# A change to a kernel

A Trainium2 kernel in raw Bass. Each change is traced through the code before it is run; then its result is given, and at the end why.

## The inputs

From the reference program:

~~~python
kernel_name = 'mk_adaln_d1_jaxref_r4_c55e5d'
_drawn_inputs = setup_inputs
def setup_inputs(seed: int=0):
    np.random.seed(seed)
    _w = jnp.asarray
    def _L0_attn_setup():
        import jax, jax.numpy as jnp
        import numpy as np
        B, T = (4, 512)
        D_MODEL = 256
        N_HEADS = 8
        HEAD_DIM = 64
        KV_LRANK = 64
        def _orthogonalize_per_head(w):
            chunks = w.reshape(N_HEADS, HEAD_DIM, D_MODEL)
            def ns(m):
                A = m @ m.T
                Bm = 1.5 * jnp.eye(HEAD_DIM, dtype=m.dtype) - 0.5 * A
                return Bm @ m
            return jax.vmap(ns)(chunks).reshape(w.shape)
        key = jax.random.key(seed)
        ks = jax.random.split(key, 6)
        def lin(k, out_dim, in_dim):
            bound = 1.0 / np.sqrt(in_dim)
            return jax.random.uniform(k, (out_dim, in_dim), jnp.float32, -bound, bound)
        Wq = _orthogonalize_per_head(lin(ks[0], N_HEADS * HEAD_DIM, D_MODEL))
        return {'x': jax.random.normal(ks[1], (B, T, D_MODEL), jnp.float32), 'Wq': Wq, 'Wkv_down': lin(ks[2], KV_LRANK, D_MODEL), 'Wk_up': lin(ks[3], N_HEADS * HEAD_DIM, KV_LRANK), 'Wv_up': lin(ks[4], N_HEADS * HEAD_DIM, KV_LRANK), 'Wo': lin(ks[5], D_MODEL, N_HEADS * HEAD_DIM)}
    _L0_attn_in = _L0_attn_setup()
    def _L0_ffn_setup():
        import jax, jax.numpy as jnp
        import numpy as np
        R = 64
        key = jax.random.key(seed)
        k1, k2, k3 = jax.random.split(key, 3)
        B, S, D_IN, D_OUT = (8, 1024, 256, 256)
        x = jax.random.normal(k1, (B, S, D_IN), dtype=jnp.float32)
        weight = jax.random.normal(k2, (D_OUT, D_IN), dtype=jnp.float32) * (1.0 / np.sqrt(D_IN))
        disha = jax.random.normal(k3, (R, D_OUT), dtype=jnp.float32) * 0.01
        return {'x': x, 'weight': weight, 'disha': disha}
    _L0_ffn_in = _L0_ffn_setup()
    _L0_c = _w((lambda *s: np.random.randn(*s).astype(np.float32) * 0.05)(16, 256))
    _L0_wmod = _w((lambda *s: np.random.randn(*s).astype(np.float32) * 0.05)(256, 6 * 256) * 256 ** (-0.5))
    _d = {'L0_attn_x': _L0_attn_in['x'], 'L0_attn_Wq': _L0_attn_in['Wq'], 'L0_attn_Wkv_down': _L0_attn_in['Wkv_down'], 'L0_attn_Wk_up': _L0_attn_in['Wk_up'], 'L0_attn_Wv_up': _L0_attn_in['Wv_up'], 'L0_attn_Wo': _L0_attn_in['Wo'], 'L0_ffn_weight': _L0_ffn_in['weight'], 'L0_ffn_disha': _L0_ffn_in['disha'], 'L0_c': _L0_c, 'L0_wmod': _L0_wmod}
    _x0 = _d['L0_attn_x']
    _d['L0_attn_x'] = jax.random.normal(jax.random.fold_in(jax.random.key(seed), 1), (16, 1024, 256), dtype=_x0.dtype)
    del _x0
    return _d
def setup_inputs(seed=0):
    import zlib
    import numpy as np
    out = dict(_drawn_inputs(seed))
    spreads = {}
    factors = {'L0_attn_Wq': 8.0,
     'L0_attn_Wkv_down': 8.0,
     'L0_attn_Wk_up': 8.0,
     'L0_attn_Wv_up': 8.0,
     'L0_attn_Wo': 8.0,
     'L0_ffn_weight': 5.997,
     'L0_ffn_disha': 37.496}
    for name, (base, spread) in spreads.items():
        noise = np.random.default_rng([zlib.crc32(name.encode()), seed]).standard_normal(out[name].shape)
        drawn = base * np.exp(spread * noise) if base else spread * noise
        out[name] = jnp.asarray(drawn.astype(out[name].dtype))
    for name, factor in factors.items():
        out[name] = (out[name] * factor).astype(out[name].dtype)
    return out
~~~

## The kernel

This version passes the check below. Parts that the changes do not touch are left out, as marked.

~~~python
from contextlib import ExitStack
import concourse.bass as bass
from concourse import mybir
P = 128
ALU = mybir.AluOpType
ACT = mybir.ActivationFunctionType
AX_X = mybir.AxisListType.X
F32 = mybir.dt.float32
F32R = mybir.dt.float32r
B, T, D = 16, 1024, 256
H, HD, R = 8, 64, 64
PAIRS = H // 2
HALF = T // 2
NT = T // P
NF = D // P
STEPS = H * NT
SCALE = float(HD) ** -0.5
EPS = 1e-5
GATE_FLOOR = 0.25
CHUNKS = 4
CT = NT // CHUNKS
RING = 4
ADDS = NT - 1
GROUPS = STEPS // NT
CUTS = 4
CUT = HALF // CUTS
MIX_LAG = CUTS + 1
MIXED = 2
MAX_LAG = 48
STATS_STEPS = (2, 2, 3, 4, 8, 8, 9, 9)
APPLY_STEPS = (6, 10)
GATE_STEPS = ((1, 13), (3, 16), (7, 17))
def step_of(kind, i):
    return {
        "norm_t": (11, 13, 14, 15)[i % 4],
        "latent": 15 + 2 * i,
        "values_t": 21 + i,
        "query": NT * (i + 2) + 2,
        "max_row": STEPS - 4 + NT * i,
        "denominator": NT * (i + 1) + 2,
        "mixed_hi": 18 + NT * i,
        "mixed_lo": 18 + NT * i,
        "out_proj": 25 + NT * i,
        "norm2_t": 30 + NT * i,
        "h2_split": 31 + NT * i,
        "ffn": 32 + NT * i,
    }[kind]
LAST = {
    "mixed_hi": (8, 8, 9, 10),
    "mixed_lo": (8, 8, 10, 11),
    "out_proj": (8, 9, 11, 14),
    "norm2_t": (10, 13, 16, 18),
    "h2_split": (11, 14, 16, 18),
    "ffn": (12, 15, 17, 19),
}
BANK_A = {"norm_t": (2 * NF, 1), "values_t": (2, 1), "max_row": (GROUPS, 1), "denominator": (GROUPS, 0), "norm2_t": (CHUNKS, -1)}
BANK_B = {"latent": (2, 1), "query": (2 * PAIRS, 1), "out_proj": (CHUNKS, -1), "ffn": (CHUNKS, -1)}
class Count:
    def __init__(self, i, per, base):
        self.i, self.per, self.base = i, per, base
    def __add__(self, k):
        if isinstance(k, Count):
            return Count(self.i, self.per + k.per, self.base + k.base)
        return Count(self.i, self.per, self.base + k)
    def __sub__(self, k):
        return self + -k
    def __mul__(self, k):
        return Count(self.i, self.per * k, self.base * k)
    __radd__, __rmul__ = __add__, __mul__
    def value(self):
        return self.i * self.per + self.base
def value(n):
    return n.value() if isinstance(n, Count) else n
class Slot:
    def __init__(self, c, par, has_n=True, has_c=True, has_o=True):
        self.c, self.n, self.o = c, c + 1, c - 1
        self.par = par
        self.has_n, self.has_c, self.has_o = has_n, has_c, has_o
        self.lists = [self._pieces(x) for x in (BANK_A, BANK_B)]
    def _batch(self, which):
        return {1: (self.n, self.has_n), 0: (self.c, self.has_c), -1: (self.o, self.has_o)}[which]
    def step(self, kind, i):
        if kind in LAST and not self.has_c:
            return LAST[kind][i]
        return step_of(kind, i)
    def _pieces(self, bank):
        found = []
        for rank, (kind, (count, which)) in enumerate(bank.items()):
            for i in range(count):
                s = self.step(kind, i)
                w = which
                if s >= STEPS:
                    s, w = s - STEPS, which - 1
                batch, there = self._batch(w)
                if there:
                    found.append((s, rank, kind, i, w))
        return sorted(found)
    def at(self, s):
        return [(kind, i, bank, self._batch(w)[0], w) for bank, pieces in enumerate(self.lists)
                for (t, _, kind, i, w) in pieces if t == s]
    def before(self, bank):
        if isinstance(self.c, int):
            return sum(len(flagged(c).lists[bank]) for c in range(-1, self.c))
        return (self.c - 1) * len(self.lists[bank]) + flagged(1).before(bank)
    def through(self, bank, kind, i):
        names = [(k, j) for (_, _, k, j, _) in self.lists[bank]]
        return self.before(bank) + names.index((kind, i))
    def max_bank(self, m, ps_max, ps_scores):
        return ps_scores if not self.has_c and self.has_n and m % 2 else ps_max
    def max_item(self, s):
        if s >= MAX_LAG:
            return (self.n, s - MAX_LAG) if self.has_n else None
        return (self.c, STEPS - MAX_LAG + s) if self.has_c else None
def flagged(c):
    return Slot(c, c % 2, has_n=c + 1 < B, has_c=0 <= c < B, has_o=c > 0)
def first(z):
    return isinstance(z.n, int) and z.n == 0
def run_slots(eng, body):
    body(flagged(-1))
    body(flagged(0))
    with eng.Fori(0, (B - 2) // 2) as i:
        for u in range(2):
            body(Slot(Count(i, 2, 1 + u), (1 + u) % 2))
    body(flagged(B - 1))
    body(flagged(B))
def need(eng, sem, count):
    if isinstance(count, Count):
        assert count.base > 0, "a wait inside the loop is against zero at first"
    if isinstance(count, Count) or count > 0:
        eng.wait_ge(sem, value(count))
def need_alone(eng, sem, count):
    need(eng, sem, count)
    eng.nop(nofuse=True)
def adaln_block(nc, x, wq, wkv_down, wk_up, wv_up, wo, weight, disha, c, wmod, out):
    gates_dram = nc.dram_tensor("gates_scratch", [B, 2 * D], F32, kind="Internal").ap()
    with ExitStack() as ctx:
        def sb(name, shape, dt=F32):
            return ctx.enter_context(nc.sbuf_tensor(name, shape, dt))
        def psum(name, shape):
            return ctx.enter_context(nc.psum_tensor(name, shape, F32))
        def sem(name):
            return ctx.enter_context(nc.semaphore(name))
# ... lines 143 to 180 left out
        prob_sum = [sb(f"prob_sum{i}", [P, T]) for i in range(2)]
        recip = sb("recip", [P, HALF])
        prob_total = recip
        mixed = [sb(f"mixed{i}", [P, PAIRS, T]) for i in range(2)]
        mixed_hi = sb("mixed_hi", [P, PAIRS, CT * P], F32R)
# ... lines 186 to 211 left out
        def mixed_parts(z, i):
            if not z.has_c and i % 2:
                return [query_m[:, j, :].rearrange("p (k n) -> p k n", k=PAIRS) for j in range(2)]
            return mixed_hi[:, :, :], mixed_lo[:, :, :]
        def group_queries(g):
            p, half = divmod(g, 2)
            return query[:, 2 * p:2 * p + 2, half * HALF:(half + 1) * HALF]
        def normed2(z, g):
            if not z.has_c and g % 2:
                return values[0][:, :, :].rearrange("p k n -> p (k n)").rearrange("p (j d) -> p j d", j=CT)
            return x_norm2[:, :, :]
# ... lines 223 to 247 left out
        a_full, b_full = full
        a_drained = sem("a_drained")
        b_drained = sem("b_drained")
        h_hi_done = sem("h_hi_done")
# ... lines 252 to 266 left out
        recips_done = sem("recips_done")
# ... lines 268 to 279 left out
        def _(sp):
# ... lines 281 to 295 left out
            def slot(z):
                for s in range(STEPS):
                    if s == 0 and z.has_n:
                        if not first(z):
                            need_alone(sp, a_full, z.before(0))
                            sp.dma_start(x_in[:, :, :], x_v[value(z.n)]).then_inc(x_loaded, 16)
                        else:
                            sp.wait_ge(gate_steps, 3 + CHUNKS)
                            for g in range(CHUNKS):
                                j, cols = g // 2, slice(g % 2 * P, (g % 2 + 1) * P)
                                sp.dma_start(gates_dram[:, g * P:(g + 1) * P], s_gate[g][:, j, cols]).then_inc(out_stored[g], 16)
                            for g in range(CHUNKS):
                                sp.wait_ge(out_stored[g], 16)
                    if s == 1 and z.has_o:
                        need_alone(sp, b_drained, z.before(1))
                        sp.dma_start(gates[:, :, :].rearrange("p k d -> p (k d)"),
                                     gates_dram[bass.ds(value(z.o), 1), :].partition_broadcast(P)).then_inc(gates_loaded, 16)
                        for g in range(CHUNKS):
                            need_alone(sp, out_stored[g], 16 * (z.o + 1))
                            sp.dma_start(x_mid[g][:, :, :], x_v[value(z.o)][:, g * CT:(g + 1) * CT, :]).then_inc(x_mid_loaded[g], 16)
                    if z.has_n and s == step_of("latent", 1) + 2:
                        need_alone(sp, b_drained, z.through(1, "latent", 1) + 1)
                        sp.dma_start(key_lo[1 - z.par][P - 1:P, :].bitcast(F32), ones_row[:, :].bitcast(F32)).then_inc(key_row_set, 16)
                    for j in range(GROUPS):
                        copy, row = STEPS + NT * (j - 1) + 1, step_of("max_row", j) + 1
                        late = row >= STEPS
                        b, there = (z.c, z.has_c) if late else (z.n, z.has_n)
                        if s == copy % STEPS and there:
                            need_alone(sp, scores_ready, 2 * NT * (GROUPS * b + j - 1))
                            if j == 0:
                                need_alone(sp, b_drained, z.through(1, "query", 1) + 1)
                            elif j == 6:
                                need_alone(sp, b_drained, z.through(1, "query", 7) + 1)
                            elif j in (2, 4):
                                need_alone(sp, b_drained, z.before(1))
                            sp.dma_start(query_m[:, j % 2, :].rearrange("p (h n) -> p h n", h=2).bitcast(F32),
                                         group_queries(j).bitcast(F32)).then_inc(query_m_copied, 16)
                        if s == row % STEPS and there:
                            need_alone(sp, a_drained, z.through(0, "max_row", j) + 1)
                            need_alone(sp, query_m_copied, 16 * (GROUPS * b + j + 1))
                            need_alone(sp, max_row_set, 16 * (GROUPS * b + j))
                            sp.dma_start(query_m[P - 1:P, j % 2, :].bitcast(F32),
                                         max_row[j % 2][:, :].bitcast(F32)).then_inc(max_row_set, 16)
                    for g in range(CHUNKS):
                        if z.has_o and s == z.step("ffn", g) + 1:
                            need_alone(sp, b_drained, z.through(1, "ffn", g) + 1)
                            sp.dma_start(out_v[value(z.o)][:, g * CT:(g + 1) * CT, :], x_mid[g][:, :, :]).then_inc(out_stored[g], 16)
            run_slots(sp, slot)
# ... lines 344 to 346 left out
        def _(pe):
# ... lines 348 to 351 left out
            for f in range(NF):
                for h in range(H):
                    rows = slice((h % 2) * HD, (h % 2) * HD + HD)
                    last = nc.tensor.matmul(fold_out[2 * f + h % 2][:, (h // 2) * R:(h // 2 + 1) * R],
                                            s_wq[rows, h // 2, f * P:(f + 1) * P], s_wk[rows, h // 2, :],
# ... lines 357 to 373 left out
            for h in range(H):
                rows = slice((h % 2) * HD, (h % 2) * HD + HD)
                bank = fold_out[2 * (h % 2) + h // 4]
                p = h // 2
                nc.tensor.matmul(bank[(h % 2) * R:(h % 2) * R + R, (p % 2) * D:(p % 2 + 1) * D],
                                 s_wv[rows, p, :], s_wo_t[rows, p, :], start=True, stop=True)
            for k in range(NF):
# ... lines 381 to 391 left out
            pe.wait_ge(gate_steps, 2)
            def project(side, rows, cols):
                products = [(w, h, f) for f in range(NF) for w, h in ((w_in_hi, h_hi), (w_in_hi, h_lo), (w_in_lo, h_hi))]
                for j, (w, h, f) in enumerate(products):
                    last = nc.tensor.matmul(side[:, :], w[:, f, rows], h[:, f, cols],
                                            start=(j == 0), stop=(j == len(products) - 1))
                return last
            def mix(z, s):
                g, k = divmod(s, NT)
                par = z.par
                if k == 0:
                    need(pe, group_mixed, GROUPS * z.c + g - 1)
                for j in range(2):
                    last = nc.tensor.matmul(ps_mix[g % 2][j * R:j * R + R, :], values[par][:, k, :],
                                     probs[:, s % RING, j * HALF:(j + 1) * HALF],
                                     start=(k == 0), stop=(k == NT - 1))
                if k == NT - 1:
                    last.then_inc(group_done, 1)
            def scores(z, s):
                g, k = divmod(s, NT)
                if z.has_c:
                    if k == 0:
                        need(pe, max_row_set, 16 * (GROUPS * z.c + g + 1))
                    if s == 0:
                        need(pe, key_row_set, 16 * (z.c + 1))
                        if isinstance(z.c, int) and z.c == 0:
                            pe.wait_ge(maxima_done, STEPS - MAX_LAG)
                    for j in range(2):
                        need(pe, exps_done, 2 * (STEPS * z.c + s) - 1 + j)
                        nc.tensor.matmul(ps_score[j], key_hi[z.par][:, k * P:(k + 1) * P],
                                         group_queries(g)[:, j, :], start=True, stop=False)
                        nc.tensor.matmul(ps_score[j], key_lo[z.par][:, k * P:(k + 1) * P],
                                         query_m[:, g % 2, j * HALF:(j + 1) * HALF],
                                         start=False, stop=True).then_inc(scores_ready, 1)
            def maximum(z, s):
                item = z.max_item(s)
                if item:
                    b, m = item
                    gm, unit = divmod(m, NT)
                    hm, qt = 2 * (gm // 2) + unit // 4, 4 * (gm % 2) + unit % 4
                    kpar = (1 - z.par) if s >= MAX_LAG else z.par
                    if m % (2 * NT) == 0:
                        made = ("query", gm + 1)
                        here = made in [p[2:4] for p in z.lists[1] if (p[4] == 0) == (s < MAX_LAG)]
                        need(pe, b_drained, z.through(1, *made) + 1 if here else z.before(1))
                    need(pe, maxima_done, STEPS * b + m - (0 if z.has_c else 1))
                    bank = z.max_bank(m, ps_max, ps_scores)
                    for half in range(2):
                        last = nc.tensor.matmul(bank[:, half * HALF:(half + 1) * HALF],
                                                query[:, hm, qt * P:(qt + 1) * P],
                                                key_hi[kpar][:, half * HALF:(half + 1) * HALF],
                                                start=True, stop=True)
                    last.then_inc(max_scores_ready, 1)
            def side_work(z, s, denominators):
                for kind, i, bank, b, w in z.at(s):
                    if (kind == "denominator") != denominators:
                        continue
                    count = z.through(bank, kind, i)
                    side = ps_side[bank]
                    if kind == "norm_t":
                        half, f = divmod(i, NF)
                        t0 = half * NT // 2
                        if f == 0:
                            need(pe, x_normed, NT * b + t0 + NT // 2)
                        need(pe, a_drained, count)
                        for t in range(4):
                            last = nc.tensor.transpose(side[:, t * P:(t + 1) * P],
                                                       x_in[:, t0 + t, f * P:(f + 1) * P], ident[:, :])
                    elif kind == "latent":
# ... lines 461 to 463 left out
                        need(pe, b_drained, count)
                        last = project(side, slice(H * R, H * R + P), slice(i * HALF, (i + 1) * HALF))
                    elif kind == "values_t":
                        if i == 0:
                            need(pe, key_hi_done, 4 * (b + 1))
                        need(pe, a_drained, count)
                        for t in range(4):
                            last = nc.tensor.transpose(side[:, t * P:(t + 1) * P],
                                                       latent_t[:, (4 * i + t) * P:(4 * i + t + 1) * P], ident[:, :])
                    elif kind == "query":
                        need(pe, b_drained, count)
                        p, half = divmod(i, 2)
                        last = project(side, slice(p * P, (p + 1) * P), slice(half * HALF, (half + 1) * HALF))
                    elif kind == "max_row":
                        need(pe, maxima_done, STEPS * b + NT * (i + 1))
                        need(pe, a_drained, count)
                        last = nc.tensor.transpose(side[0:NT, 0:P], neg_max[:, NT * i:NT * (i + 1)], ident[:, :])
                    elif kind == "denominator":
                        need(pe, adds_done, ADDS * (GROUPS * b + i + 1))
                        need(pe, a_drained, count)
                        for j in range(2):
                            last = nc.tensor.matmul(side[j * R:(j + 1) * R, :], ones_cols[:, :],
                                                    prob_sum[i % 2][:, j * HALF:(j + 1) * HALF], start=True, stop=True)
                    elif kind == "out_proj":
                        if i == 0:
                            need(pe, w_out_split, b + 1)
                        need(pe, mixed_split, CHUNKS * b + i + 1)
                        need(pe, b_drained, count)
                        m_hi, m_lo = mixed_parts(z, i)
                        products = [(mp, wp, p) for p in range(PAIRS)
                                    for mp, wp in ((m_hi, w_out_hi), (m_lo, w_out_hi), (m_hi, w_out_lo))]
                        for j in range(CT):
                            for q, (mp, wp, p) in enumerate(products):
                                last = nc.tensor.matmul(side[:, j * D:(j + 1) * D], mp[:, p, j * P:(j + 1) * P],
                                                        wp[:, p, :], start=(q == 0), stop=(q == len(products) - 1))
                    elif kind == "norm2_t":
                        need(pe, x_normed2, NT * b + CT * (i + 1))
                        need(pe, a_drained, count)
                        for f in range(NF):
                            for j in range(CT):
                                last = nc.tensor.transpose(side[:, (f * CT + j) * P:(f * CT + j + 1) * P],
                                                           normed2(z, i)[:, j, f * P:(f + 1) * P], ident[:, :])
                    elif kind == "ffn":
                        need(pe, h2_split, CHUNKS * b + i + 1)
                        if i == 0:
                            need(pe, w_ffn_split, b + 1)
                        need(pe, b_drained, count)
                        products = [(hp, wp, f) for f in range(NF)
                                    for hp, wp in ((h2_hi, w_ffn_hi), (h2_lo, w_ffn_hi), (h2_hi, w_ffn_lo))]
                        for j in range(CT):
                            for q, (hp, wp, f) in enumerate(products):
                                last = nc.tensor.matmul(side[:, j * D:(j + 1) * D], hp[:, f, j * P:(j + 1) * P],
                                                        wp[:, f, :], start=(q == 0), stop=(q == len(products) - 1))
                    last.then_inc(full[bank], 1)
            def mixes(z, s):
                if s == 0 and z.has_o:
                    if not z.has_c:
                        need(pe, exps_done, 2 * STEPS * z.c)
                    zo = Slot(z.o, 1 - z.par)
                    for t in range(STEPS - MIXED, STEPS):
                        mix(zo, t)
                if s > 0 and z.has_c and s % MIXED == 0:
                    if s == MIXED:
                        need(pe, a_drained, values_drained(z))
                    for t in range(s - MIXED, s):
                        mix(z, t)
            def slot(z):
                for s in range(STEPS):
                    scores(z, s)
                    if s % MIXED == 0:
                        mixes(z, s)
                        side_work(z, s, denominators=True)
                    maximum(z, s)
                    side_work(z, s, denominators=False)
            def values_drained(z):
                before = flagged(z.c - 1) if isinstance(z.c, int) else Slot(z.c - 1, 1 - z.par)
                if not isinstance(z.c, int):
                    names = [(kind, i) for (_, _, kind, i, _) in before.lists[0]]
                    return z.before(0) - (len(names) - names.index(("values_t", 1)) - 1)
                return before.through(0, "values_t", 1) + 1
            run_slots(pe, slot)
        @block.scalar
        def _(act):
            act.wait_ge(c_loaded, 32)
            nc.scalar.activation(s_silu[:, 0, :, :], s_c, ACT.Exp, scale=-1.0).then_inc(exp_c_made, 1)
            def split_h2(z, g):
                need(act, a_drained, z.through(0, "norm2_t", g) + 1)
                need(act, b_full, z.through(1, "ffn", g - 1) + 1 if g else z.before(1))
                nc.scalar.activation(h2_hi[:, :, :], h2_t[:, :, :], ACT.Copy).then_inc(h2_hi_done, 1)
            act.wait_ge(fold_a_kept, 8)
            nc.scalar.activation(w_in_hi[:, :, :], s_w_in, ACT.Copy).then_inc(w_hi_done, 1)
            def slot(z):
                for s in range(STEPS):
                    if z.has_c:
                        old = s - RING
                        go, ko = divmod(old, NT)
                        need(act, adds_done, ADDS * (GROUPS * z.c + go) + max(ko, 1))
                        for half in range(2):
                            need(act, scores_ready, 2 * (STEPS * z.c + s) + half + 1)
                            nc.scalar.activation(probs[:, s % RING, half * HALF:(half + 1) * HALF], ps_score[half],
                                                 ACT.Exp, scale=SCALE).then_inc(exps_done, 1)
                    if s == GATE_STEPS[1][z.has_c] and z.has_o:
                        need(act, gated, 2 * (z.o + 1))
                        nc.scalar.activation(w_out_hi[:, :, :], w_out_gated[:, :, :], ACT.Copy).then_inc(w_out_hi_done, 1)
                        nc.scalar.activation(w_ffn_hi[:, :, :], w_ffn_gated, ACT.Copy).then_inc(w_ffn_hi_done, 1)
                    for g in range(CHUNKS):
                        if z.has_o and z.has_c and s == z.step("h2_split", g):
                            split_h2(z, g)
                    for g in range(CHUNKS):
                        if z.has_o and s == z.step("mixed_hi", g):
                            if g == 0:
                                need(act, group_mixed, GROUPS * (z.o + 1))
                            old = g - 1 if z.has_c else g - 2
                            need(act, b_full, z.through(1, "out_proj", old) + 1 if old >= 0 else z.before(1))
                            nc.scalar.activation(mixed_parts(z, g)[0], mixed[1 - z.par][:, :, g * CT * P:(g + 1) * CT * P],
                                                 ACT.Copy).then_inc(mixed_hi_done, 1)
                    for kind, i, bank, b, w in z.at(s):
                        count = z.through(bank, kind, i)
                        if kind == "query":
                            need(act, b_full, count + 1)
# ... lines 584 to 587 left out
                        elif kind == "latent":
                            need(act, b_full, count + 1)
                            cols = slice(i * HALF, (i + 1) * HALF)
                            nc.scalar.activation(key_hi[1 - z.par][:, cols], ps_b[:, :], ACT.Copy).then_inc(key_hi_done, 1)
                            nc.scalar.activation(latent_t[:, cols], ps_b[:, :], ACT.Copy).then_inc(key_hi_done, 1)
                        elif kind == "norm_t":
                            if i == 0:
                                need(act, mod1_set, b + 1)
                            need(act, a_full, count + 1)
                            half, f = divmod(i, NF)
                            need(act, h_split, 2 * NF * b + i - 1)
                            cols = slice(half * HALF, (half + 1) * HALF)
                            for part, done in ((h_hi[:, f, cols], h_hi_done), (h_whole[:, i % 2, :], a_drained)):
                                nc.scalar.activation(part, ps_a[:, :], ACT.Identity,
                                                     scale=mod1[:, f:f + 1], bias=mod1[:, NF + f:NF + f + 1]).then_inc(done, 1)
                        elif kind == "values_t":
                            need(act, a_full, count + 1)
                            nc.scalar.activation(values[1 - z.par][:, 4 * i:4 * i + 4, :],
                                                 ps_a[:, :].rearrange("p (t n) -> p t n", t=4)[:, :, 0:R],
                                                 ACT.Copy).then_inc(a_drained, 1)
                        elif kind == "denominator":
                            need(act, a_full, count + 1)
                            need(act, group_mixed, GROUPS * b + i)
                            nc.scalar.activation(prob_total[:, :], ps_a[:, :], ACT.Copy).then_inc(a_drained, 1)
                        elif kind == "norm2_t":
                            if i == 0:
                                need(act, mod2_set, b + 1)
                            need(act, a_full, count + 1)
                            for f in range(NF):
                                last = nc.scalar.activation(h2_t[:, f, :], ps_a[:, f * CT * P:(f + 1) * CT * P], ACT.Identity,
                                                            scale=mod2[:, f:f + 1], bias=mod2[:, NF + f:NF + f + 1])
                            last.then_inc(a_drained, 1)
                            if not z.has_c:
                                split_h2(z, i)
                        elif kind == "max_row":
                            need(act, a_full, count + 1)
                            need(act, max_row_set, 16 * (GROUPS * b + i - 1))
                            nc.scalar.activation(max_row[i % 2][:, :], ps_a[0:NT, 0:P], ACT.Copy).then_inc(a_drained, 1)
            run_slots(act, slot)
        @block.gpsimd
        def _(pool):
# ... lines 629 to 635 left out
            def inverse_root(moments, rstd, steps, count):
                nc.gpsimd.tensor_scalar(rstd[:, 0, :], moments[:, :, 1], EPS, None, ALU.add).then_inc(steps, 1)
                nc.gpsimd.tensor_scalar(rstd[:, 2, :], moments[:, :, 0], -1.0, None, ALU.mult).then_inc(steps, 1)
                need(pool, steps, count + 2)
                n = rstd.shape[2]
                nc.gpsimd.tensor_tensor(out=rstd[:, 1, :], in0=rstd[:, 0, :], in1=minus_half[:, 0:n], op=ALU.pow).then_inc(steps, 1)
                need_alone(pool, steps, count + 3)
            def add_probs(z, s):
                g, k = divmod(s, NT)
                if k == 0:
                    return
                done = ADDS * (GROUPS * z.c + g) + k - 1
                total = prob_sum[g % 2]
                need(pool, exps_done, 2 * (STEPS * z.c + s + 1))
                if k > 1:
                    need(pool, adds_done, done)
                before = probs[:, (s - 1) % RING, :] if k == 1 else total[:, :]
                nc.gpsimd.tensor_tensor(out=total[:, :], in0=before, in1=probs[:, s % RING, :], op=ALU.add).then_inc(adds_done, 1)
            def slot(z):
                for s in range(STEPS):
                    if s == 0 and z.has_o:
                        add_probs(Slot(z.o, 1 - z.par), STEPS - 1)
                    if s > 0 and z.has_c:
                        add_probs(z, s - 1)
                    if s == 0:
                        if z.has_o:
                            need(pool, a_drained, z.before(0))
                            nc.gpsimd.tensor_copy(mod2[:, :], mod_cols[:, bass.ds(value(z.o), 1), 4:8].rearrange("p b k -> p (b k)")).then_inc(mod2_set, 1)
                    if s in APPLY_STEPS and z.has_n:
                        half = APPLY_STEPS.index(s)
                        tiles = slice(half * NT // 2, (half + 1) * NT // 2)
                        need_alone(pool, stats1_steps, 2 * NT * z.n + NT * (half + 1))
                        inverse_root(moments1[:, tiles, :], rstd1[:, :, tiles], rstd1_steps, 3 * (2 * z.n + half))
                        for t in range(NT)[tiles]:
                            nc.gpsimd.tensor_scalar(x_in[:, t, :], x_in[:, t, :], rstd1[:, 2, t:t + 1], rstd1[:, 1, t:t + 1],
                                                    ALU.add, ALU.mult).then_inc(x_normed, 1)
                    if s == APPLY_STEPS[-1] and z.has_n:
                        need(pool, a_drained, z.before(0))
                        if first(z):
                            pool.wait_ge(fold_b_kept, 10)
                        nc.gpsimd.tensor_copy(mod1[:, :], mod_cols[:, bass.ds(value(z.n), 1), 0:4].rearrange("p b k -> p (b k)")).then_inc(mod1_set, 1)
                    if s == GATE_STEPS[0][z.has_c] and z.has_o:
                        need(pool, gates_loaded, 16 * (z.o + 1))
                        need(pool, b_full, z.before(1))
                        nc.gpsimd.tensor_tensor(out=w_out_gated[:, :, :], in0=w_out[:, :, :],
                                                in1=gates[:, 0:1, :].broadcast_to([P, PAIRS, D]), op=ALU.mult).then_inc(gated, 1)
                        nc.gpsimd.tensor_tensor(out=w_ffn_gated[:, :, :], in0=w_ffn[:, :, :],
                                                in1=gates[:, 1:2, :].broadcast_to([P, NF, D]), op=ALU.mult).then_inc(gated, 1)
                    for g in range(CHUNKS):
                        if z.has_o and s == z.step("out_proj", g) + 2:
                            need_alone(pool, stats2_steps, 2 * (NT * z.o + CT * (g + 1)))
                            inverse_root(moments2[g % 2], rstd2[g % 2], rstd2_steps, 3 * (CHUNKS * z.o + g))
                            for j in range(CT):
                                nc.gpsimd.tensor_scalar(normed2(z, g)[:, j, :], x_mid[g][:, j, :], rstd2[g % 2][:, 2, j:j + 1],
                                                        rstd2[g % 2][:, 1, j:j + 1], ALU.add, ALU.mult).then_inc(x_normed2, 1)
            run_slots(pool, slot)
        @block.vector
        def _(dve):
            def statistics(n, t):
                if t == 0:
                    need(dve, x_loaded, 16 * (n + 1))
                nc.vector.bn_stats(stats1[:, t, :], x_in[:, t, :]).then_inc(stats1_steps, 1)
                need_alone(dve, stats1_steps, 2 * (NT * n + t) + 1)
                nc.vector.bn_aggr(moments1[:, t, :], stats1[:, t, :]).then_inc(stats1_steps, 1)
            dve.wait_ge(exp_c_made, 1)
            nc.vector.tensor_scalar(s_silu[:, 1, :, :], s_silu[:, 0, :, :], 1.0, None, ALU.add).then_inc(silu_steps, 1)
            dve.wait_ge(silu_steps, 1)
            nc.vector.reciprocal(s_silu[:, 0, :, :], s_silu[:, 1, :, :]).then_inc(silu_steps, 1)
            dve.wait_ge(silu_steps, 2)
            nc.vector.tensor_tensor(s_silu[:, 2, :, :], s_silu[:, 0, :, :], s_c, ALU.mult).then_inc(silu_steps, 1)
            for t in range(NT):
                statistics(0, t)
            dve.wait_ge(fold_a, 1)
            fold_out = [ps_score[0], ps_score[1], ps_mix[0], ps_mix[1]]
            for f in range(NF):
                for j in range(2):
                    nc.vector.tensor_copy(w_query[:, f, :].rearrange("p (k j n) -> p k j n", k=PAIRS, j=2)[:, :, j, :],
                                          fold_out[2 * f + j][:, 0:PAIRS * R].rearrange("p (k n) -> p k n", k=PAIRS)).then_inc(fold_a_kept, 1)
            for k in range(NF):
                nc.vector.tensor_copy(s_wo_t[:, :, k * P:(k + 1) * P],
                                      ps_max[:, k * HALF:(k + 1) * HALF].rearrange("p (q n) -> p q n", q=PAIRS)).then_inc(fold_a_kept, 1)
            for j in range(2):
                nc.vector.tensor_copy(w_latent[:, :, j * R:(j + 1) * R],
                                      ps_a[:, 0:NF * R].rearrange("p (f n) -> p f n", f=NF)).then_inc(fold_a_kept, 1)
            dve.wait_ge(fold_a, 2)
            sign, size = s_gate[0], s_gate[1]
            raw = ps_b[0:B, :].rearrange("p (j n) -> p j n", j=2)
            nc.vector.tensor_scalar(sign, raw, 0.0, 2.0, ALU.is_ge, ALU.mult).then_inc(fold_a_kept, 1)
            dve.wait_ge(fold_a_kept, 9)
            nc.vector.tensor_scalar(sign, sign, -1.0, None, ALU.add).then_inc(gate_steps, 1)
            dve.wait_ge(gate_steps, 1)
            nc.vector.tensor_tensor(size, raw, sign, ALU.mult).then_inc(gate_steps, 1)
            dve.wait_ge(gate_steps, 2)
            nc.vector.tensor_scalar(size, size, GATE_FLOOR, None, ALU.max).then_inc(gate_steps, 1)
            dve.wait_ge(gate_steps, 3)
            for g in range(CHUNKS):
                j, cols = g // 2, slice(g % 2 * P, (g % 2 + 1) * P)
                nc.vector.tensor_tensor(s_gate[g][:, j, cols], size[:, j, cols], sign[:, j, cols], ALU.mult).then_inc(gate_steps, 1)
            dve.wait_ge(fold_b, 1)
            for j in range(2):
                for k in range(2):
                    nc.vector.tensor_copy(w_out[j * R:(j + 1) * R, 2 * k:2 * k + 2, :],
                                          fold_out[2 * j + k][j * R:(j + 1) * R, :].rearrange("p (q n) -> p q n", q=2)).then_inc(fold_b_kept, 1)
            for k in range(NF):
                nc.vector.tensor_tensor(w_ffn[:, k, :], ps_max[:, k * HALF:k * HALF + D], s_disha, ALU.add).then_inc(fold_b_kept, 1)
            cols = ps_a[:, 0:8 * B].rearrange("p (j b) -> p b j", b=B)
            for j in range(2):
                nc.vector.tensor_scalar(mod_cols[:, :, 4 * j:4 * j + 4], cols[:, :, 4 * j:4 * j + 4], 0.0, None, ALU.add).then_inc(fold_b_kept, 1)
            dve.wait_ge(fold_b_kept, 8)
            for j in range(2):
                nc.vector.tensor_scalar(mod_cols[:, :, 4 * j:4 * j + 2], mod_cols[:, :, 4 * j:4 * j + 2], 1.0, None, ALU.add).then_inc(fold_b_kept, 1)
            def divide(z, s):
                for lag in range(1, MIX_LAG + 1):
                    for kind, i, bank, b, w in z.at(s - lag):
                        if kind != "denominator":
                            continue
                        if lag <= CUTS:
                            if lag == 1:
                                need(dve, a_drained, z.through(bank, kind, i) + 1)
                            cols = slice((lag - 1) * CUT, lag * CUT)
                            nc.vector.reciprocal(recip[:, cols], prob_total[:, cols]).then_inc(recips_done, 1)
                            continue
                        need(dve, recips_done, CUTS * (GROUPS * b + i + 1))
                        need(dve, group_done, GROUPS * b + i + 1)
                        mpar = z.par if w == 0 else 1 - z.par
                        p, half = divmod(i, 2)
                        nc.vector.tensor_tensor(mixed[mpar][:, p, half * HALF:(half + 1) * HALF], ps_mix[i % 2][:, :],
                                                recip[:, :], ALU.mult).then_inc(group_mixed, 1)
            dve.wait_ge(w_hi_done, 1)
            nc.vector.tensor_tensor(w_in_lo[:, :, :], s_w_in, w_in_hi[:, :, :].bitcast(F32), ALU.subtract).then_inc(w_split, 1)
            def slot(z):
                for s in range(STEPS):
                    item = z.max_item(s)
                    if item:
                        b, m = item
                        need(dve, max_scores_ready, STEPS * b + m + 1)
                        nc.vector.tensor_reduce(neg_max[:, m:m + 1], z.max_bank(m, ps_max, ps_scores)[:, :], AX_X, ALU.max, negate=True).then_inc(maxima_done, 1)
                    divide(z, s)
                    if s == GATE_STEPS[2][z.has_c] and z.has_o:
                        need(dve, w_out_hi_done, z.o + 1)
                        nc.vector.tensor_tensor(w_out_lo[:, :, :], w_out_gated[:, :, :], w_out_hi[:, :, :].bitcast(F32),
                                                ALU.subtract).then_inc(w_out_split, 1)
                        need(dve, w_ffn_hi_done, z.o + 1)
                        nc.vector.tensor_tensor(w_ffn_lo[:, :, :], w_ffn_gated, w_ffn_hi[:, :, :].bitcast(F32),
                                                ALU.subtract).then_inc(w_ffn_split, 1)
                    for g in range(CHUNKS):
                        if z.has_o and s == z.step("mixed_lo", g):
                            need(dve, mixed_hi_done, CHUNKS * z.o + g + 1)
                            hi, lo = mixed_parts(z, g)
                            nc.vector.tensor_tensor(lo, mixed[1 - z.par][:, :, g * CT * P:(g + 1) * CT * P],
                                                    hi.bitcast(F32), ALU.subtract).then_inc(mixed_split, 1)
                    for kind, i, bank, b, w in z.at(s - 1):
                        if kind == "norm_t":
                            need(dve, h_hi_done, 2 * NF * b + i + 1)
                            need(dve, a_drained, z.through(bank, kind, i) + 1)
                            half, f = divmod(i, NF)
                            cols = slice(half * HALF, (half + 1) * HALF)
                            nc.vector.tensor_tensor(h_lo[:, f, cols], h_whole[:, i % 2, :], h_hi[:, f, cols].bitcast(F32),
                                                    ALU.subtract).then_inc(h_split, 1)
                    for t in range(NT):
                        if z.has_n and not first(z) and s == STATS_STEPS[t]:
                            statistics(z.n, t)
                    for g in range(CHUNKS):
                        if z.has_o and s == z.step("h2_split", g):
                            need(dve, h2_hi_done, CHUNKS * z.o + g + 1)
                            nc.vector.tensor_tensor(h2_lo[:, :, :], h2_t[:, :, :], h2_hi[:, :, :].bitcast(F32),
                                                    ALU.subtract).then_inc(h2_split, 1)
                    for kind, i, bank, b, w in z.at(s):
                        if bank == 0:
                            continue
                        count = z.through(bank, kind, i)
                        if kind == "query":
                            need(dve, query_hi_done, 4 * PAIRS * b + 2 * (i + 1))
                            p, half = divmod(i, 2)
                            cols = slice(half * HALF, (half + 1) * HALF)
                            for j in range(2):
                                last = nc.vector.tensor_tensor(query[R:P, 2 * p + j, cols], ps_b[j * R:(j + 1) * R, :],
                                                               query[0:R, 2 * p + j, cols].bitcast(F32), ALU.subtract)
                            last.then_inc(b_drained, 1)
                        elif kind == "latent":
                            need(dve, key_hi_done, 4 * b + 2 * (i + 1))
                            cols = slice(i * HALF, (i + 1) * HALF)
                            nc.vector.tensor_tensor(key_lo[1 - z.par][:, cols], ps_b[:, :],
                                                    key_hi[1 - z.par][:, cols].bitcast(F32), ALU.subtract).then_inc(b_drained, 1)
                        elif kind == "out_proj":
                            need(dve, b_full, count + 1)
                            need(dve, x_mid_loaded[i], 16 * (b + 1))
# ... lines 823 to 828 left out
                            for j in range(CT):
                                nc.vector.bn_aggr(moments2[i % 2][:, j, :], stats2[i % 2][:, j, :]).then_inc(stats2_steps, 1)
                        elif kind == "ffn":
                            need(dve, b_full, count + 1)
                            nc.vector.tensor_tensor(x_mid[i][:, :, :], ps_b[:, :].rearrange("p (j d) -> p j d", j=CT),
                                                    x_mid[i][:, :, :], ALU.add).then_inc(b_drained, 1)
            run_slots(dve, slot)
_INS = ['L0_attn_x', 'L0_attn_Wq', 'L0_attn_Wkv_down', 'L0_attn_Wk_up', 'L0_attn_Wv_up', 'L0_attn_Wo',
        'L0_ffn_weight', 'L0_ffn_disha', 'L0_c', 'L0_wmod']
_OUTS = [((B, T, D), 'float32')]
def kernel(**inputs):
# ... lines 840 to 845 left out
    for name in _INS:
        a = _np.ascontiguousarray(inputs[name])
        arrays[f"in_{name}_dram"] = a
        args.append(nc.dram_tensor(f"in_{name}_dram", a.shape, _mybir.dt.from_np(a.dtype), kind="ExternalInput").ap())
    for i, (shape, dtype) in enumerate(_OUTS):
        dt = _mybir.dt.from_np(_np.dtype(dtype))
        args.append(nc.dram_tensor(f"out_{i}_dram", shape, dt, kind="ExternalOutput").ap())
# ... lines 853 to 857 left out
~~~

## The check

Each version is built for the chip and then run in the instruction-level simulator with its race detector on. The run must end, and the outputs must be finite and agree with the reference within bounds. A version can fail by a data race, a semaphore race, a deadlock, NaN or inf, wrong values, a read of memory that it has not written, or a refusal by the build. The simulator fills memory that was never written with NaN and refuses most reads of bytes that still belong to an earlier tile.

## Change 1, to the kernel above

~~~diff
--- before.py
+++ after.py
@@ -24,7 +24,7 @@
 GROUPS = STEPS // NT
 CUTS = 4
 CUT = HALF // CUTS
-MIX_LAG = CUTS + 1
+MIX_LAG = CUTS
 MIXED = 2
 MAX_LAG = 48
 STATS_STEPS = (2, 2, 3, 4, 8, 8, 9, 9)
@@ -32,18 +32,18 @@
 GATE_STEPS = ((1, 13), (3, 16), (7, 17))
 def step_of(kind, i):
     return {
-        "norm_t": (11, 13, 14, 15)[i % 4],
+        "norm_t": (10, 12, 14, 15)[i % 4],
         "latent": 15 + 2 * i,
-        "values_t": 21 + i,
+        "values_t": 20 + 2 * i,
         "query": NT * (i + 2) + 2,
         "max_row": STEPS - 4 + NT * i,
-        "denominator": NT * (i + 1) + 2,
+        "denominator": NT * (i + 1) + 3,
         "mixed_hi": 18 + NT * i,
         "mixed_lo": 18 + NT * i,
-        "out_proj": 25 + NT * i,
+        "out_proj": 24 + NT * i,
         "norm2_t": 30 + NT * i,
         "h2_split": 31 + NT * i,
-        "ffn": 32 + NT * i,
+        "ffn": 36 + NT * i,
     }[kind]
 LAST = {
     "mixed_hi": (8, 8, 9, 10),
@@ -516,24 +516,24 @@
                                                         wp[:, f, :], start=(q == 0), stop=(q == len(products) - 1))
                     last.then_inc(full[bank], 1)
             def mixes(z, s):
-                if s == 0 and z.has_o:
+                if s == 1 and z.has_o:
                     if not z.has_c:
                         need(pe, exps_done, 2 * STEPS * z.c)
                     zo = Slot(z.o, 1 - z.par)
                     for t in range(STEPS - MIXED, STEPS):
                         mix(zo, t)
-                if s > 0 and z.has_c and s % MIXED == 0:
-                    if s == MIXED:
+                if s > 1 and z.has_c and s % MIXED == 1:
+                    if s == MIXED + 1:
                         need(pe, a_drained, values_drained(z))
-                    for t in range(s - MIXED, s):
+                    for t in range(s - MIXED - 1, s - 1):
                         mix(z, t)
             def slot(z):
                 for s in range(STEPS):
                     scores(z, s)
-                    if s % MIXED == 0:
+                    maximum(z, s)
+                    if s % MIXED == 1:
                         mixes(z, s)
                         side_work(z, s, denominators=True)
-                    maximum(z, s)
                     side_work(z, s, denominators=False)
             def values_drained(z):
                 before = flagged(z.c - 1) if isinstance(z.c, int) else Slot(z.c - 1, 1 - z.par)
@@ -749,11 +749,11 @@
                     for kind, i, bank, b, w in z.at(s - lag):
                         if kind != "denominator":
                             continue
-                        if lag <= CUTS:
-                            if lag == 1:
-                                need(dve, a_drained, z.through(bank, kind, i) + 1)
-                            cols = slice((lag - 1) * CUT, lag * CUT)
-                            nc.vector.reciprocal(recip[:, cols], prob_total[:, cols]).then_inc(recips_done, 1)
+                        if lag == 1:
+                            need(dve, a_drained, z.through(bank, kind, i) + 1)
+                        cols = slice((lag - 1) * CUT, lag * CUT)
+                        nc.vector.reciprocal(recip[:, cols], prob_total[:, cols]).then_inc(recips_done, 1)
+                        if lag < MIX_LAG:
                             continue
                         need(dve, recips_done, CUTS * (GROUPS * b + i + 1))
                         need(dve, group_done, GROUPS * b + i + 1)
~~~

### Trace

1. Hunks in order.
 - `MIX_LAG = CUTS` changes from 5 to 4; touches `divide`, `recip`, `recips_done`.
 - `step_of`: `norm_t` 10,12,14,15; `values_t` 20,22; `denominator` 8i+11; `out_proj` 24+8i; `ffn` 36+8i. Touches the piece order of both side banks and with it `through` counts. `LAST` keeps its values.
 - `mixes` moves to odd steps, one later; touches `ps_mix`, `probs`, `group_done`. `maximum` now precedes the mixes and denominators in a PE step.
 - `divide`: the last reciprocal and the multiply share one step.

2. Are all denominators still issued by PE? They sit at 11,19,...,59, and i=7 at 67, wrapped to 3 of the next slot with w=-1. All are odd, so the guard `s % MIXED == 1` reaches each one. None is dropped.

3. Does PE issue order match the sorted lists behind the counts? Bank A per slot: denominators 3,11,19,...; max_row 60,4,12,20,28,36,44,52; norm_t 10,12,14,15; values_t 20,22; norm2_t 30,38,46,54. Denominators run first within a step but rank fourth, so a step shared with a norm_t, values_t or max_row piece would hang PE. No other bank A piece is on one of their steps: norm_t 3 at 15 is odd, yet 15 is not 3 mod 8. New pairs are norm_t 1 with max_row 2 at 12, and values_t 0 with max_row 3 at 20. PE and ACT both walk `z.at(s)` in rank order, so ACT drains norm_t 1 before PE passes `need(pe, a_drained, count)` for max_row 2. Bank B: query 2,10,...,58; latent 15,17; out_proj 24..48; ffn 36..60: no shared step. The `LAST` slot has its denominator at 3 and norm2_t at 10,13,16,18.

4. Are all mixes covered? s=3 takes t=0,1; s=5 takes 2,3; s=63 takes 60,61; s=1 of the next slot takes 62,63. Each t appears once. Has the exponential been written? `scores(z,s)` waits `exps_done` at 2(64c+s) for j=1, that is, all through step s-1, and t is at most s-2. In the drain slot, `need(pe, exps_done, 2 * STEPS * z.c)` covers 62 and 63.

5. Can ACT overwrite a ring slot of `probs` before the later mix has read it? t=0 is mixed at PE step 3. ACT rewrites slot 0 at step 4, after `scores_ready` from `scores(z,4)`, which PE issues after that mix. The Trainium skill's TensorE page states that matmuls start and complete in program order, so the increment follows the mix. t=62 is mixed at step 1 of the next slot and rewritten at step 2, likewise; t=60 is mixed at 63 and rewritten at 0. The margin is smaller, but ordered.

6. `ps_mix` and `group_done`: group 0 ends at PE step 9 and is multiplied by DVE at 11+4=15. Group 2 starts at PE step 19 with `group_mixed` at least 8c+1, group 0's multiply. For group 7, the multiply is at step 7 of the next slot, as before (2+5). In the last slot `mixed_hi` at 8 follows it.

7. Does the merged `divide` read an unfinished reciprocal? Lags 1 to 4 write cuts 0 to 3; at lag 4 the fourth increments `recips_done`, and then `need(dve, recips_done, CUTS * (GROUPS * b + i + 1))` precedes the multiply. Four increments per group match the constant. ACT's rewrite of `recip` for the next denominator waits for `group_mixed` 8b+i. Same-engine read after write carries its semaphore wait.

8. `prob_sum`: denominator i now reads at PE step 8i+11. Pool rewrites that buffer for group i+2 at s=8i+17 after `exps_done`, which follows the scores of PE step 8i+17. For i=7, read at 3, rewrite at 9. Closed through the PE order.

9. Does norm_t 0 at step 10 form a cycle? ACT step 10 waits `mod1_set`, which Pool sets at its own step 10. Pool there needs the exponentials of step 9, the statistics of DVE step 9, and `z.before(0)` drains. ACT has passed step 9, and DVE step 9 needs only PE's maximum of step 9. PE's norm_t 0 needs Pool step 6. ACT's exponential at step 12 needs the add of t=9, which Pool issues first in step 10. No edge returns.

10. Does norm_t 0 overwrite `h_hi` that query 7, also at step 10, still reads? norm_t 0 writes f=0, columns 0:512. Query 7 has half 1, columns 512:1024. Query 6, half 0, was on PE at step 2, before the transposes whose `a_full` ACT awaits. norm_t 2 writes half 1 at 14, after query 7. `h_whole` rotation: i=2 waits `h_split` 4b+1, made by DVE at 11; i=3 waits 4b+2, made at 13. The latent branch's first waits are left out (side_work); norm_t 3 still precedes latent 0 at 15.

11. `x_norm2` with out_proj earlier: Pool writes group g at 26+8g after `stats2_steps`, which follow out_proj g at PE 24+8g, behind norm2_t g-1 at 22+8g. The overwrite is ordered. The DVE lines of out_proj are partly left out; their printed entry wait is `b_full`.

12. `h2_t` and the later ffn: ffn 0 at 36 waits `h2_split`, and norm2_t 1 at 38 comes after it on PE, so ACT's rewrite of `h2_t` follows DVE's read. `split_h2` 1 at 39 waits `b_full` of ffn 0 before `h2_hi`, and DVE's `h2_lo` waits `h2_hi_done`. ffn 3 at 60 is stored by SP at 61; the next gated weights wait `b_full` at `z.before(1)`. SP's order at 37 and 61 waits on row 5 or 0 and then on ffn, both earlier PE steps.

13. `maximum` earlier in its step waits for the previous reduce, at DVE step s-1, hence DVE work through s-2. That work needs denominators only from PE step s-3 at the latest. No cycle. `mixed_hi` 1 at 26 waits out_proj 0 at 24. `values_t` 1 at 22 precedes the first mix of the next slot; `values_drained` reads the new list by name. In slot 1 the Count formula gives four too few, since slot 0 lacks norm2_t, but PE has already awaited drains past values_t 1 to issue its later bank A pieces.

14. No suspicion survives. The riskiest new access is ACT's overwrite of `probs` one step after the mix, closed by `scores_ready` on the later in-order matmul. The forecast is a pass; what remains uncertain is a shift in the left-out lines.

Verdict before the run: it passes the check (chance of passing: 88 in 100).

### Result

The version passed the check. It also gave the right result on a Trainium2 chip.

## Why change 1 passed

A near version deadlocked:

~~~text
DeadlockException: Deadlock detected!
simulate(): machine quiescent with 22 timeline(s) still parked — deadlock:
  Core 0: PE waits for DVE, DVE waits for PE.
  The program has branches, so an instruction said to be still to come may never run.
  Core 0: PE is stuck at I-1919 (Matmult, kernel.py:405): group_mixed (Sem151) is 6 and must be >= 7. DVE I-10966 (TensorTensor, kernel.py:762) would add 1, but comes 20 instructions after I-10924, where DVE is stuck; 21 more instructions would add to it.
[cut]
~~~

From that version to this one:

~~~diff
--- before.py
+++ after.py
@@ -25,5 +25,5 @@
 CUTS = 4
 CUT = HALF // CUTS
-MIX_LAG = CUTS + 1
+MIX_LAG = CUTS
 MIXED = 2
 MAX_LAG = 48
@@ -750,9 +750,9 @@
                         if kind != "denominator":
                             continue
-                        if lag <= CUTS:
-                            if lag == 1:
-                                need(dve, a_drained, z.through(bank, kind, i) + 1)
-                            cols = slice((lag - 1) * CUT, lag * CUT)
-                            nc.vector.reciprocal(recip[:, cols], prob_total[:, cols]).then_inc(recips_done, 1)
+                        if lag == 1:
+                            need(dve, a_drained, z.through(bank, kind, i) + 1)
+                        cols = slice((lag - 1) * CUT, lag * CUT)
+                        nc.vector.reciprocal(recip[:, cols], prob_total[:, cols]).then_inc(recips_done, 1)
+                        if lag < MIX_LAG:
                             continue
                         need(dve, recips_done, CUTS * (GROUPS * b + i + 1))
~~~

`divide` looks only inside one slot: it scans `z.at(s - lag)` for `s` below `STEPS` (64), so a denominator near the end of the slot must get every lag by step 63. With the new spacing, group 6's denominator sits at 8·6+11 = 59. `MIX_LAG = CUTS` puts its multiply at 59+4 = 63, the last step. The fourth reciprocal shares that step, and `if lag < MIX_LAG: continue` lets the code fall through to the multiply. Group 7 wraps to step 3 and is multiplied at 7.

The near version differs only there. With lag 5 the multiply would fall at step 64. No slot has that step, and the next slot's `z.at(s - lag)` does not look back, so the instruction is never issued.

That fits the message. Groups 0 to 5 leave `group_mixed` at 6. The value 7 is what `need(pe, group_mixed, GROUPS * z.c + g - 1)` asks for at c = 1, g = 0, the first mix of slot 1, at PE step 3. The next DVE increment is likely group 7's multiply at step 8. DVE is likely parked on `max_scores_ready` from PE's step 4; the message prints no such wait.

The old kernel had 58+5 = 63. The deciding rule comes from the code.

The trace in hindsight. The verdict holds, but the trace did not test the place that nearly broke. Step 6 worked the multiply for group 0 (11+4 = 15) and for group 7 (step 7 of the next slot), and step 7 checked that the four reciprocals and the multiply are in order. Neither added 59+4 = 63 for group 6, the one whose lag reaches the end of the slot; step 2 stopped at the denominator on 59. Step 10 admits that the latent branch's first waits are left out, step 11 that part of DVE's out_proj is; the pass settles both doubts in the simulator, and the right result on the chip adds that run.

To carry over. When a change moves a step or a lag in a schedule that is unrolled per slot, add the lag to the latest step of each kind and check that the sum still falls inside the slot. A piece looked up by `s - lag` is silently dropped past the end.
